# Reworked attention-to-expert tail: tensor-engine filler matmuls paced by semaphores, an earlier transpose of the second norm, and reordered routing weights

A Trainium2 kernel in raw Bass, reviewed for correctness before it was run.

## The reference

~~~python
import numpy as np
import jax
import jax.numpy as jnp
def _softmax(x, axis=-1):
    return jax.nn.softmax(x, axis=axis)
def _gelu(x):
    return jax.nn.gelu(x, approximate=True)
def _silu(x):
    return jax.nn.silu(x)
def _sigmoid(x):
    return jax.nn.sigmoid(x)
def _layernorm(x, axis=-1, eps=1e-05):
    m = jnp.mean(x, axis=axis, keepdims=True)
    v = jnp.var(x, axis=axis, keepdims=True)
    return (x - m) / jnp.sqrt(v + eps)
def _scatter_add(tgt, idx, src, axis=0):
    return tgt.at[idx].add(src)
def _segment_sum(src, seg, n):
    return jax.ops.segment_sum(src, seg, n)
kernel_name = 'mk_adaln_d1_jaxref_r8_3ce4e8'
def setup_inputs(seed: int=0):
    np.random.seed(seed)
    _w = jnp.asarray
    def _L0_attn_setup():
        import jax, jax.numpy as jnp
        import numpy as np
        B, S, D = (4, 256, 128)
        H = 16
        HD = D // H
        key = jax.random.key(seed)
        ks = jax.random.split(key, 5)
        x = jax.random.normal(ks[0], (B, S, D), dtype=jnp.float32)
        w_qkv = jax.random.normal(ks[1], (3 * D, D), dtype=jnp.float32) * (1.0 / np.sqrt(D))
        b_qkv = jax.random.normal(ks[2], (3 * D,), dtype=jnp.float32) * 0.01
        w_out = jax.random.normal(ks[3], (D, D), dtype=jnp.float32) * (1.0 / np.sqrt(D))
        b_out = jax.random.normal(ks[4], (D,), dtype=jnp.float32) * 0.01
        return {'x': x, 'w_qkv': w_qkv, 'b_qkv': b_qkv, 'w_out': w_out, 'b_out': b_out}
    _L0_attn_in = _L0_attn_setup()
    def _L0_ffn_setup():
        import jax, jax.numpy as jnp
        import numpy as np
        import math
        DMODEL = 128
        DFF = 512
        NUM_EXPERTS = 8
        TOPK = 2
        CAP_FACTOR = 1.25
        EPS = 1.1920929e-07
        def _trunc_normal(key, shape, fan_in, scale=1.0):
            std = scale * (1.0 / fan_in) ** 0.5
            return jax.random.truncated_normal(key, -2.0, 2.0, shape, jnp.float32) * std
        key = jax.random.key(seed)
        ks = jax.random.split(key, 5)
        return {'x': jax.random.normal(ks[0], (2, 256, DMODEL), jnp.float32), 'router_weight': _trunc_normal(ks[1], (NUM_EXPERTS, DMODEL), DMODEL), 'ff_pre_act_weight': _trunc_normal(ks[2], (NUM_EXPERTS, DFF, DMODEL), DMODEL), 'gate_weight': _trunc_normal(ks[3], (NUM_EXPERTS, DFF, DMODEL), DMODEL), 'ff_post_act_weight': _trunc_normal(ks[4], (NUM_EXPERTS, DMODEL, DFF), DFF)}
    _L0_ffn_in = _L0_ffn_setup()
    _L0_c = _w((lambda *s: np.random.randn(*s).astype(np.float32) * 0.05)(4, 128))
    _L0_wmod = _w((lambda *s: np.random.randn(*s).astype(np.float32) * 0.05)(128, 6 * 128) * 128 ** (-0.5))
    _d = {'L0_attn_x': _L0_attn_in['x'], 'L0_attn_w_qkv': _L0_attn_in['w_qkv'], 'L0_attn_b_qkv': _L0_attn_in['b_qkv'], 'L0_attn_w_out': _L0_attn_in['w_out'], 'L0_attn_b_out': _L0_attn_in['b_out'], 'L0_ffn_router_weight': _L0_ffn_in['router_weight'], 'L0_ffn_ff_pre_act_weight': _L0_ffn_in['ff_pre_act_weight'], 'L0_ffn_gate_weight': _L0_ffn_in['gate_weight'], 'L0_ffn_ff_post_act_weight': _L0_ffn_in['ff_post_act_weight'], 'L0_c': _L0_c, 'L0_wmod': _L0_wmod}
    _x0 = _d['L0_attn_x']
    _d['L0_attn_x'] = jax.random.normal(jax.random.fold_in(jax.random.key(seed), 1), (4, 1024, 128), dtype=_x0.dtype)
    del _x0
    return _d
def reference(L0_attn_x, L0_attn_w_qkv, L0_attn_b_qkv, L0_attn_w_out, L0_attn_b_out, L0_ffn_router_weight, L0_ffn_ff_pre_act_weight, L0_ffn_gate_weight, L0_ffn_ff_post_act_weight, L0_c, L0_wmod):
    def _L0_attn_ref(x, w_qkv, b_qkv, w_out, b_out):
        import jax, jax.numpy as jnp
        import numpy as np
        B, S, D = (4, 256, 128)
        H = 16
        HD = D // H
        b, s, d = x.shape
        qkv = x @ w_qkv.T + b_qkv
        q, k, v = jnp.split(qkv, 3, axis=2)
        q = q.reshape(b, s, H, HD).transpose(0, 2, 1, 3)
        k = k.reshape(b, s, H, HD).transpose(0, 2, 1, 3)
        v = v.reshape(b, s, H, HD).transpose(0, 2, 1, 3)
        att = jnp.einsum('bhqd,bhkd->bhqk', q, k) / np.sqrt(HD)
        causal = jnp.tril(jnp.ones((s, s), dtype=bool))
        att = jnp.where(causal[None, None], att, -jnp.inf)
        att = jax.nn.softmax(att, axis=-1)
        y = jnp.einsum('bhqk,bhkd->bhqd', att, v)
        y = y.transpose(0, 2, 1, 3).reshape(b, s, d)
        return y @ w_out.T + b_out
    def _L0_ffn_ref(x, router_weight, ff_pre_act_weight, gate_weight, ff_post_act_weight):
        import jax, jax.numpy as jnp
        import numpy as np
        import math
        DMODEL = 128
        DFF = 512
        NUM_EXPERTS = 8
        TOPK = 2
        CAP_FACTOR = 1.25
        EPS = 1.1920929e-07
        def _trunc_normal(key, shape, fan_in, scale=1.0):
            std = scale * (1.0 / fan_in) ** 0.5
            return jax.random.truncated_normal(key, -2.0, 2.0, shape, jnp.float32) * std
        orig_shape = x.shape
        h = x.reshape(-1, DMODEL)
        T = h.shape[0]
        logits = jnp.einsum('th,eh->te', h, router_weight)
        probs = jax.nn.softmax(logits.astype(jnp.float32), axis=-1)
        topk_probs, selected = jax.lax.top_k(probs, TOPK)
        topk_probs = topk_probs / jnp.maximum(topk_probs.sum(-1, keepdims=True), EPS)
        flat_tokens = jnp.repeat(jnp.arange(T), TOPK)
        flat_experts = selected.reshape(-1)
        flat_weights = topk_probs.reshape(-1)
        A = T * TOPK
        capacity = max(1, math.ceil(CAP_FACTOR * A / NUM_EXPERTS))
        weight_order = jnp.argsort(-flat_weights, stable=True)
        grouped_order = jnp.argsort(flat_experts[weight_order], stable=True)
        sort_order = weight_order[grouped_order]
        se = flat_experts[sort_order]
        st = flat_tokens[sort_order]
        sw = flat_weights[sort_order]
        counts = jnp.bincount(se, length=NUM_EXPERTS)
        offsets = jnp.cumsum(counts) - counts
        slot = jnp.arange(A) - offsets[se]
        keep = slot < capacity
        sw = jnp.where(keep, sw, 0.0)
        token_wsum = jnp.zeros(T, jnp.float32).at[st].add(sw)
        kept_w = sw / jnp.maximum(token_wsum[st], EPS)
        FC = NUM_EXPERTS * capacity
        dispatch = jnp.where(keep, se * capacity + slot, FC)
        expert_inputs = jnp.zeros((FC + 1, DMODEL), x.dtype).at[dispatch].set(h[st])
        expert_inputs = expert_inputs[:FC].reshape(NUM_EXPERTS, capacity, DMODEL)
        pre = jnp.einsum('ech,edh->ecd', expert_inputs, ff_pre_act_weight)
        gate = jnp.einsum('ech,edh->ecd', expert_inputs, gate_weight)
        expert_out = jnp.einsum('ecd,ehd->ech', pre * jax.nn.silu(gate), ff_post_act_weight)
        eo_flat = jnp.concatenate([expert_out.reshape(FC, DMODEL), jnp.zeros((1, DMODEL), x.dtype)], axis=0)
        updates = eo_flat[dispatch] * kept_w.astype(x.dtype)[:, None]
        out = jnp.zeros((T, DMODEL), x.dtype).at[st].add(updates)
        return out.reshape(orig_shape)
    x = L0_attn_x
    mod = (_silu(L0_c) @ L0_wmod).reshape(L0_c.shape[0], 6, 1, -1)
    sa, ca, ga, sb, cb, gb = (mod[:, 0], mod[:, 1], mod[:, 2], mod[:, 3], mod[:, 4], mod[:, 5])
    ga = (2 * (ga >= 0) - 1) * jnp.maximum(jnp.abs(ga), 0.25)
    gb = (2 * (gb >= 0) - 1) * jnp.maximum(jnp.abs(gb), 0.25)
    h = _layernorm(x, axis=-1) * (1 + ca) + sa
    x = x + ga * _L0_attn_ref(h, L0_attn_w_qkv, L0_attn_b_qkv, L0_attn_w_out, L0_attn_b_out)
    h = _layernorm(x, axis=-1) * (1 + cb) + sb
    x = x + gb * _L0_ffn_ref(h, L0_ffn_router_weight, L0_ffn_ff_pre_act_weight, L0_ffn_gate_weight, L0_ffn_ff_post_act_weight)
    return x
_drawn_inputs = setup_inputs
def setup_inputs(seed=0):
    import zlib
    import numpy as np
    out = dict(_drawn_inputs(seed))
    spreads = {}
    factors = {'L0_attn_b_qkv': 8.0, 'L0_attn_b_out': 8.0}
    for name, (base, spread) in spreads.items():
        noise = np.random.default_rng([zlib.crc32(name.encode()), seed]).standard_normal(out[name].shape)
        drawn = base * np.exp(spread * noise) if base else spread * noise
        out[name] = jnp.asarray(drawn.astype(out[name].dtype))
    for name, factor in factors.items():
        out[name] = (out[name] * factor).astype(out[name].dtype)
    return out
~~~

## The kernel before

This version passed the check below.

Parts that the change does not touch are left out, as marked.

~~~python
from contextlib import ExitStack
import concourse.bass as bass
from concourse import mybir
ALU = mybir.AluOpType
ACT = mybir.ActivationFunctionType
F32 = mybir.dt.float32
BF16 = mybir.dt.bfloat16
F32R = mybir.dt.float32r
I32 = mybir.dt.int32
AX = mybir.AxisListType
P = 128
NB, S, D = 4, 1024, 128
H, HD = 16, 8
GH = 4
NG = H // GH
NN = NB * NG
T = NB * S
NT = T // P
BT = S // P
NE, F = 8, 512
CAP = 1280
SLOTS = NE * CAP
ST = CAP // P
FC = F // P
CH = ((0, 4), (4, 4), (8, 2))
ROW = D + 2
EPS_LN = 1e-5
EPS = 1.1920929e-07
NEG = -1e30
FAR = 1048576.0
SCALE = float(HD) ** -0.5
QUNITS = [
# ... lines 33 to 42 left out
NQU = 2 * len(QUNITS)
KUNITS = [
# ... lines 45 to 54 left out
NK = len(KUNITS)
NKU = GH * NK
NP = 4
SENDS = {
# ... lines 59 to 64 left out
ROUTES = [(0, 2 * BT), (2 * BT, BT), (NT - BT, BT // 2), (NT - BT // 2, BT // 2)]
LAST_PACE = [0, 2, 4, 6, 8, 8, 9, 9]
NP2 = GH // 2
KR, KM = 48, 51
# ... lines 69 to 71 left out
MASKED = [any(diagonal(p) for p in kind) for kind in KUNITS]
NMASK = sum(MASKED)
QSTEP = [2 * u - 12 for u in range(NQU)]
EARLY = sum(q < 0 for q in QSTEP)
NSTEP, MSTEP = 23, 29
ROOM = (0, 1, 2, 0)
COMMON = {11: ("late_out",), 21: ("early_out",), MSTEP: ("maxima",)}
VSTEP = {9: 0, 11: 1, 15: 2, 21: 3, 23: 4, 27: 5, 31: 6, 35: 7}
FILLERS = [{}, {16: 1, 20: 1}, {}, {}]
FIRST_FILLERS = {0: 1, 2: 1, 4: 1, 6: 1, 8: 1}
LAST_FILLERS = {s: 1 for s in range(4, 36, 2)}
MIXED = [
# ... lines 84 to 98 left out
RINGS = [[ring(mix, m) for m in range(NG)] for mix in (False, True)]
# ... lines 100 to 102 left out
def build(nc, x, wqkvT, bqkv, bv, woT, bout, rT, w1T, wgT, w2T, cT, wmod, out):
    with ExitStack() as ctx:
        def sb(name, shape, dt=F32):
            return ctx.enter_context(nc.sbuf_tensor(name, shape, dt))
        def sem(name):
            return ctx.enter_context(nc.semaphore(name))
        def dram(name, shape, dt=F32):
            return nc.dram_tensor(name, shape, dt, kind="Internal").ap()
        k_parts = dram("k_parts", [NN, 2, 3, 16, S], BF16)
        q_parts = dram("q_parts", [NN, 2, 3, 16, S], BF16)
        slot_rows = dram("slot_rows", [SLOTS, ROW])
        sums = dram("sums", [T + CAP, D])
        xs = sb("xs", [P, NT, D])
        vals = sb("vals", [P, NN, BT, 32])
        ys = sb("ys", [P, 2 * CAP])
        modrow = sb("modrow", [P, NB, 4, D])
# ... lines 119 to 203 left out
        stack = attention.enter_context(nc.sbuf_tensor("stack", [P, 2 * NG * S], F32))
        prob_all = attention.enter_context(nc.sbuf_tensor("prob_all", [P, NP * GH * 512], F32))
# ... lines 206 to 229 left out
        NX = ST * ROW
# ... lines 231 to 237 left out
        psum = ctx.enter_context(nc.psum_tensor("psum", [P, 8, 512], F32))
# ... lines 239 to 258 left out
        pool_waited, act_waited, dve_waited = sem("pool_waited"), sem("act_waited"), sem("dve_waited")
        gates_folded, yT_mm, yT_ready, proj_mm, bias_in, x1_ready = (
            sem(n) for n in ("gates_folded", "yT_mm", "yT_ready", "proj_mm", "bias_in", "x1_ready"))
        n2_stats, n2_aggr, n2_step, rstd2_ready, h2_step, h2_ready, h2_kept, h2T_mm, h2T_ready = (
            sem(n) for n in ("n2_stats", "n2_aggr", "n2_step", "rstd2_ready", "h2_step", "h2_ready", "h2_kept",
                             "h2T_mm", "h2T_ready"))
        logit_mm, logit_ready, route_step, lg_shifted, exp_l, chosen, prefix_mm, prefix_read, idx_ready, scattered = (
            sem(n) for n in ("logit_mm", "logit_ready", "route_step", "lg_shifted", "exp_l", "chosen", "prefix_mm",
                             "prefix_read", "idx_ready", "scattered"))
        last_norm = sem("last_norm")
        iotas, rev_ready, dest_ready, dest_in = (sem(n) for n in ("iotas", "rev_ready", "dest_ready", "dest_in"))
        redo_ready, last_step, redo_step, chosen_part, chosen_mm, above_part, above_mm = (
            sem(n) for n in ("redo_ready", "last_step", "redo_step", "chosen_part", "chosen_mm", "above_part",
                             "above_mm"))
        bis_step, bis_part, bis_count, redo_prefix_in, redo_prefix_mm, redo_idx, redo_rows, resent, dispatched = (
            sem(n) for n in ("bis_step", "bis_part", "bis_count", "redo_prefix_in", "redo_prefix_mm", "redo_idx",
                             "redo_rows", "resent", "dispatched"))
        rows_in = [sem(f"rows_in{i}") for i in range(2)]
        weights_in = [sem(f"weights_in{i}") for i in range(2)]
# ... lines 278 to 289 left out
        QB = [0, 2]
        KB = [4, 5, 7]
        PV, MISC = 6, 7
        def bank_of(mix, m, user):
            return KB[RINGS[mix][m].index(user) % 3]
        def masks_before(kind):
            return sum(MASKED[:kind])
        @block.sync
        def _(sp):
# ... lines 299 to 385 left out
            for m in range(NG - 1):
                group(NB - 1, m, False)
            sp.wait_ge(k_scores, NN * NKU)
            sp.wait_ge(dispatched, 1)
            for q in range(2):
                load_rows(q, q)
# ... lines 392 to 413 left out
        def _(pool):
# ... lines 415 to 501 left out
            def second_deviation(b, half):
                pool.wait_ge(n2_step, b * 2 + half + 1)
                nc.gpsimd.tensor_tensor(rstd2[half][:], vpe2[half][:], mhalf[:, 0:4], ALU.pow
                                        ).then_inc(rstd2_ready, 1)
            def second_norm(b, half):
                c = b * 2 + half
                second_deviation(b, half)
                h = rows_of(b)[:, 0, 4 * half:4 * half + 4, 0:D]
                nc.gpsimd.tensor_tensor(h, xs[:, bass.ds(c * 4, 4), :],
                                        mv2[half][:, :, 0:1].to_broadcast([P, 4, D]), ALU.subtract
                                        ).then_inc(h2_step, 1)
                pool.wait_ge(rstd2_ready, c + 1)
                pool.wait_ge(h2_step, c * 3 + 1)
                nc.gpsimd.tensor_tensor(h, h, rstd2[half][:].unsqueeze(2).to_broadcast([P, 4, D]), ALU.mult
# ... lines 516 to 544 left out
            def scatter_ready(b, route, copies):
                pool.wait_ge(row_weights, route + 1)
                pool.wait_ge(idx_ready, route + 1)
                pool.wait_ge(h2_kept, copies)
                pool.wait_ge(dest_in, b + 1)
                pool.wait_ge(filled, 16 * NG)
                pool.sem_inc(pool_waited, 1)
            def scatter_rows(b, first, last):
                ids, t0 = ((idxb, 0), (idxb, BT), (last_idx, 0), (last_idx, BT))[b]
                for i in range(first, last):
                    t, k = divmod(i, 2)
                    nc.gpsimd.indirect_dma_start(
                        slot_rows, bass.IndirectOffsetOnAxis(ap=ids[:, k, t0 + t:t0 + t + 1], axis=0),
                        rows_of(b)[:, k, t, :], None, bounds_check=SLOTS - 1, oob_is_err=False).then_inc(scattered, 16)
            def group(b, m, last, mix):
                n = b * NG + m
                for kind in range(NK):
# ... lines 562 to 571 left out
                    if kind == 2:
                        if not last:
                            after(pool, pv_done, n * NK)
                            pool.sem_inc(pool_waited, 1)
# ... lines 576 to 597 left out
                    if n in SENDS and SENDS[n][kind]:
# ... lines 599 to 601 left out
                        for i in range(SENDS[n][kind]):
# ... lines 603 to 606 left out
                            begun[0] += 1
                    if last and kind >= 2:
                        if kind == 2:
                            pool.wait_ge(scattered, 2 * (32 * BT))
                            scatter_ready(NB - 2, 1, (NB - 1) * 4)
                        if not MASKED[kind]:
# ... lines 613 to 643 left out
            pool.wait_ge(h2_kept, NB * 4)
            pool.wait_ge(scattered, NB * 32 * BT)
            with pool.If(again > 0):
                pool.wait_ge(redo_idx, 3)
                for b in range(NB):
# ... lines 649 to 662 left out
                    pool.wait_ge(resent, (b + 1) * 32 * BT)
            pool.sem_inc(dispatched, 1)
            for half in range(2):
                scale_x1(NB - 1, half)
            low_weights(1, 1)
            def send(j, q, before_it, last):
                e = j * 2 + q
                after(pool, sent[1 - q], (before_it + q) * (16 * ST))
                for n, (s0, ns) in enumerate(CH):
                    if not last:
                        pool.wait_ge(y_ready, e * ST + s0 + ns)
                        pool.sem_inc(pool_waited, 1)
                    for st in range(s0, s0 + ns):
                        if last:
                            pool.wait_ge(y_ready, e * ST + st + 1)
                            pool.sem_inc(pool_waited, 1)
# ... lines 679 to 693 left out
        def _(pe):
# ... lines 695 to 799 left out
            def project_out(b, half, bank):
# ... lines 801 to 805 left out
                mm.then_inc(proj_mm, 1)
            def turn_h2(b, half, bank):
                pe.wait_ge(h2_ready, b * 2 + half + 1)
                for i in range(4):
# ... lines 810 to 819 left out
            def prefix_counts(route, bank):
# ... lines 821 to 825 left out
                nc.tensor.matmul(psum[:, bank, n:2 * n], onesb[:], m, start=True, stop=True).then_inc(prefix_mm, 1)
            def keep_clock(bank, count):
                for i in range(count):
                    nc.tensor.matmul(psum[:, bank, :].rearrange("p (a q) -> p a q", a=4), identb[:],
                                     onesb[:].unsqueeze(1).to_broadcast([P, 4, P]), start=True, stop=True)
            def group(b, m, first, more, mix):
                n = b * NG + m
                fillers = FIRST_FILLERS if first else LAST_FILLERS if n == NN - 1 else FILLERS[m] if mix else {}
                nxt = (m + 1) % NG
                p = b - 1
# ... lines 836 to 838 left out
                def absent(user):
                    return user == "none" or ((user == "late_out" and first) or (user == "maxima" and more == 0)
                                                or (user == "early_out" and n == NN - 1)
                                                or (user == "prefix" and b != 2))
                def take(user):
# ... lines 844 to 860 left out
                    elif slots[j] in ("added0", "added1"):
                        pe.wait_ge(x1_ready, p * 2 + 1 + (slots[j] == "added1"))
                    elif slots[j] in ("rows0", "rows1"):
                        pe.wait_ge(h2T_ready, p * 2 + 1 + (slots[j] == "rows1"))
                    elif slots[j] == "logits":
                        pe.wait_ge(logit_ready, p + 1)
                    else:
                        assert slots[j] == "prefix"
                        pe.wait_ge(prefix_read, p)
                    return KB[i % 3]
                for s in range(NKU):
                    ahead, u = divmod(s // 2 + EARLY, NQU)
# ... lines 873 to 877 left out
                    bank = take(s)
                    keep_clock(bank, fillers.get(s, 0))
                    key = key_piece(m, s, bank, 0)
                    if asked and s % 2 == 0:
# ... lines 882 to 894 left out
                        turn_y(p, half, take(f"heads{half}"))
                    if mix and m == 1 and s in (3, 13):
                        half = int(s == 13)
                        project_out(p, half, take(f"added{half}"))
                    if mix and m == 1 and s == 27:
                        turn_h2(p, 0, take("rows0"))
                    if mix and m == 2 and s == 7:
                        turn_h2(p, 1, take("rows1"))
                    if mix and m == 2 and s == 15:
                        route_logits(p * BT, BT, take("logits"))
                    if mix and m == 3 and s == 9 and b == 2:
                        prefix_counts(0, take("prefix"))
                    if n == NN - 1 and s == 7:
                        prefix_counts(1, 1)
                    if s == 11 and not first:
                        turn(2 * n, 1, take("late_out"))
                    if n == NN - 1 and s == 19:
                        turn(2 * n + 1, 0, 2)
                    if n < NN - 1 and s == 21:
                        turn(2 * n + 1, 0, take("early_out"))
                    if s == MSTEP and more > 0:
                        max_rows(n + 1, take("maxima"))
                    if n == NN - 1 and s == 22:
                        turn_y(b, 0, 0)
                    if n == NN - 1 and s == 25:
                        project_out(b, 0, 1)
                    if s == 5 and not first:
                        values(n - 1, m + 3, 8)
                    if s == 9:
                        after(pe, o_copied, 2 * n)
                    if s == 21:
                        pe.wait_ge(o_copied, 2 * n + 1)
                    if s in VSTEP:
                        values(n, m, VSTEP[s])
            pe.wait_ge(part_res, 4 * NB)
            pe.wait_ge(v_ready, 2 * NB)
            pe.wait_ge(staged[0], 192)
            pe.wait_ge(stacks_clear, 1)
            for u in range(NQU):
                query_unit(0, 0, u, u < 2)
            keep_clock(PV, 4)
            max_rows(0, MISC)
            pe.wait_ge(staged[1], 192)
            for u in range(EARLY):
                query_unit(1, 1, u, False)
                keep_clock(PV, 2)
            for m in range(NG):
                group(0, m, m == 0, 2, False)
            for b in range(1, NB - 1):
                for m in range(NG):
                    group(b, m, False, 2, True)
            for m in range(NG):
                group(NB - 1, m, False, min(2, NG - 1 - m), True)
            turn_h2(NB - 1, 0, 3)
            route_logits(NT - BT, 4, 2)
            values(NN - 1, NG - 1, 8)
            turn(2 * NN, 1, 0)
            turn_y(NB - 1, 1, 1)
            project_out(NB - 1, 1, 3)
            prefix_counts(2, 2)
            turn_h2(NB - 1, 1, 0)
            route_logits(NT - 4, 4, 1)
            prefix_counts(3, 3)
            pe.wait_ge(redo_ready, 1)
            again = pe.value_load(redo[0:1, 0:1], min_val=0, max_val=1)
            with pe.If(again > 0):
                with pe.Fori(0, 30) as i:
                    pe.wait_ge(bis_part, i + 1)
                    nc.tensor.matmul(psum[:, 0, 0:NE], onesb[:], part8[:], start=True, stop=True).then_inc(bis_count, 1)
                pe.wait_ge(above_part, 1)
                nc.tensor.matmul(psum[:, 3, 0:NE], onesb[:], part8[:], start=True, stop=True).then_inc(above_mm, 1)
                for k in range(2):
                    pe.wait_ge(redo_prefix_in, k + 1)
                    m = maskb[:].rearrange("p e t -> p (e t)")
                    nc.tensor.matmul(psum[:, 1 + k, 0:256], before[:], m, start=True, stop=True)
                    nc.tensor.matmul(psum[:, 1 + k, 256:512], onesb[:], m, start=True, stop=True
                                     ).then_inc(redo_prefix_mm, 1)
            def turn_rows(e, q, n):
                s0, ns = CH[n]
                if n < 2:
                    after(pe, x_low, e * 3 if n == 0 else e * 3 - 1)
                else:
                    pe.wait_ge(x_low, e * 3 + 1)
                for i in range(ns):
                    mm = nc.tensor.transpose(psum[:, n % 2, i * P:i * P + P], xr[q][:, s0 + i, 0:D], identf[:])
                mm.then_inc(rT_mm, 1)
            def split_product(out_ap, left, right):
                for i, (a, b) in enumerate(((0, 0), (0, 1), (1, 0))):
                    mm = nc.tensor.matmul(out_ap, left[a], right[b], start=i == 0, stop=i == 2)
                return mm
            def up(e, q, n):
                s0, ns = CH[n]
                for f in range(FC):
                    k = (e * 3 + n) * FC + f
                    for j, read, done in ((1, silu_ready, gate_mm), (0, hid_ready, up_mm)):
                        after(pe, read, k - 1)
# ... lines 991 to 995 left out
            def down(e, q, n, par):
                s0, ns = CH[n]
                pe.wait_ge(hid_ready, (e * 3 + n) * FC + FC)
                after(pe, y_ready, e * ST + (CH[1][0] + CH[1][1] - ST, 0, CH[0][1])[n])
                for i in range(ns):
                    for f in range(FC):
                        c = 2 * F + f * D
                        mm = nc.tensor.matmul(psum[:, 6 + par, i * P:i * P + P], hid[par][:, f, i * P:i * P + P],
                                              w_raw[q][:, c:c + D], start=f == 0, stop=f == FC - 1)
                mm.then_inc(down_mm, 1)
            def expert(j, q, last):
                e = j * 2 + q
                pe.wait_ge(w_low, e + 1)
                pe.wait_ge(x_low, e * 3 + 3)
                if last:
                    pe.wait_ge(w2_in[q], j * 16 + 16)
                    for n, par in enumerate((q, 1 - q, q)):
                        up(e, q, n)
                        down(e, q, n, par)
                    return
                up(e, q, 0)
                up(e, q, 1)
                pe.wait_ge(w2_in[q], j * 16 + 16)
                down(e, q, 0, q)
                up(e, q, 2)
                if not last:
                    pe.wait_ge(rows_in[1 - q], (j + q) * 16 + 16)
                    turn_rows(e + 1, 1 - q, 0)
                    turn_rows(e + 1, 1 - q, 1)
                down(e, q, 1, 1 - q)
                if not last:
                    turn_rows(e + 1, 1 - q, 2)
                down(e, q, 2, q)
            pe.wait_ge(rows_in[0], 16)
            for n in range(3):
                turn_rows(0, 0, n)
            for q in range(2):
                expert(0, q, False)
            with pe.Fori(1, NE // 2 - 1) as j:
                for q in range(2):
                    expert(j, q, False)
            for q in range(2):
                expert(NE // 2 - 1, q, q == 1)
        @block.scalar
        def _(act):
            def normalise(b, half):
                c = b * 2 + half
                after(act, xT_mm, c - 1)
                if half == 0:
                    act.wait_ge(ln_rstd, b * 2 + 2)
                for i in range(4):
                    k = 4 * half + i
                    ins = nc.scalar.activation(xn[half][:, i, :], xs[:, c * 4 + i, :], ACT.Identity,
                                               bias=offset[b % 2][:, k:k + 1], scale=rstd[b % 2][:, k:k + 1])
                ins.then_inc(ln_norm, 1)
            act.wait_ge(wmod_in, 32)
            nc.scalar.activation(et[:], ct[:], ACT.Exp, scale=-1.0).then_inc(exp_c, 1)
            for b in range(NB):
                act.wait_ge(modrow_mm, b + 1)
                nc.scalar.activation(modrow[:, b, 0:2, :], psum[:, b, 0:256], ACT.Copy).then_inc(modrow_copied, 1)
                nc.scalar.activation(modrow[:, b, 2:4, :], psum[:, b, 256:512], ACT.Copy).then_inc(modrow_copied, 1)
            for half in range(2):
                normalise(0, half)
            act.wait_ge(modcol_ready, 2)
            def modulate(b, half):
                act.wait_ge(xT_mm, b * 2 + half + 1)
# ... lines 1062 to 1085 left out
                        modulate(b + 1, half)
                    middle_parts(b, half)
            def max_copy(n, bank):
                act.wait_ge(mT_mm, n + 1)
                if not (isinstance(n, int) and n == 0):
                    act.wait_ge(m_rows, n * 32)
                nc.scalar.activation(mT[:], psum[:, bank, :].bitcast(BF16)[0:96, 0:P], ACT.Copy
                                     ).then_inc(mT_copied, 1)
            def out_copy(count, chunk, turned):
                act.wait_ge(pv_done, count)
                after(act, oT_mm, turned)
                nc.scalar.activation(osb[chunk][:], psum[:, PV, :], ACT.Copy).then_inc(o_copied, 1)
            def y_out(b, half, bank):
                act.wait_ge(yT_mm, b * 2 + half + 1)
                nc.scalar.activation(yT[half][:], psum[:, bank, :], ACT.Copy).then_inc(yT_ready, 1)
            def h2_out(b, half, bank):
                act.wait_ge(h2T_mm, b * 2 + half + 1)
                nc.scalar.activation(h2T[half], psum[:, bank, :], ACT.Copy).then_inc(h2T_ready, 1)
            def logits_exp(route):
                act.wait_ge(lg_shifted, route + 1)
                act.sem_inc(act_waited, 1)
                l0, nt = ROUTES[route][0] % (2 * BT), ROUTES[route][1]
                nc.scalar.activation(lg[:, l0:l0 + nt, :], lg[:, l0:l0 + nt, :], ACT.Exp).then_inc(exp_l, 1)
            def group(b, m, first, last, mix):
                n = b * NG + m
                for s in range(NKU):
                    kind, h = divmod(s, GH)
                    if h == 0:
                        if kind >= NP:
                            act.wait_ge(pv_done, n * NK + (4 if kind == 6 else kind - 3))
                        elif not first:
                            act.wait_ge(pv_done, n * NK + kind - 3)
                    act.wait_ge(k_scores, n * NKU + s + 1)
                    nc.scalar.activation(probs[(m + kind) % NP][:, h, :], psum[:, bank_of(mix, m, s), :],
                                         ACT.Exp, scale=SCALE).then_inc(exped, 1)
                    if s == 6 and not first:
                        out_copy(n * NK, 1, n * 2 - 2)
                    if s == (16 if last else 18):
                        out_copy(n * NK + 3, 0, n * 2 - 1)
                    if mix and m == 0 and s in (18, 28):
                        y_out(b - 1, s // 28, bank_of(mix, m, f"heads{s // 28}"))
                    if mix and m == 1 and s == 28:
                        h2_out(b - 1, 0, bank_of(mix, m, "rows0"))
                    if mix and m == 2 and s == 8:
                        h2_out(b - 1, 1, bank_of(mix, m, "rows1"))
                    if mix and m == 2 and s == 23 and b > 1:
                        logits_exp(b - 2)
                    if s == MSTEP and not last:
                        max_copy(n + 1, bank_of(mix, m, "maxima"))
                    if last and s == 23:
                        y_out(b, 0, 0)
            max_copy(0, MISC)
            for m in range(NG):
                group(0, m, m == 0, False, False)
            for b in range(1, NB - 1):
                for m in range(NG):
                    group(b, m, False, False, True)
            for m in range(NG):
                group(NB - 1, m, False, m == NG - 1, True)
            h2_out(NB - 1, 0, 3)
            logits_exp(2)
            out_copy(NN * NK, 1, NN * 2 - 2)
            def high_weights(e, q, k):
                act.wait_ge(weights_in[q], k * 32 + 32)
                act.sem_inc(act_waited, 1)
                nc.scalar.activation(w_h[q][:], w_raw[q][:, 0:2 * F], ACT.Copy).then_inc(w_high, 1)
            y_out(NB - 1, 1, 1)
            high_weights(0, 0, 0)
            h2_out(NB - 1, 1, 0)
            logits_exp(3)
            high_weights(1, 1, 0)
            def high_rows(e, q, n):
                s0, ns = CH[n]
                act.wait_ge(rT_mm, e * 3 + n + 1)
                nc.scalar.activation(x_h[q][:, s0 * P:(s0 + ns) * P], psum[:, n % 2, 0:ns * P], ACT.Copy
                                     ).then_inc(x_high, 1)
            def silu(e, n):
                ns = CH[n][1]
                for f in range(FC):
                    k = (e * 3 + n) * FC + f
                    after(act, hid_ready, k - 1)
                    act.wait_ge(gate_mm, k + 1)
                    nc.scalar.activation(sg[f % 2][:, 0:ns * P], psum[:, 3 + 2 * (f % 2), 0:ns * P], ACT.Silu
                                         ).then_inc(silu_ready, 1)
            def results_out(e, q, n, par):
                s0, ns = CH[n]
                act.wait_ge(down_mm, e * 3 + n + 1)
                for i in range(ns):
                    nc.scalar.activation(yo[q][:, s0 + i, :], psum[:, 6 + par, i * P:i * P + P], ACT.Copy,
                                         scale=weight_of[q][:, s0 + i:s0 + i + 1]).then_inc(y_ready, 1)
            def expert(j, q, last):
                e = j * 2 + q
                if last:
                    silu(e, 0)
                    act.wait_ge(sent[q], j * (16 * ST))
# ... lines 1181 to 1191 left out
                silu(e, 2)
                if not last:
                    high_rows(e + 1, 1 - q, 0)
                    high_rows(e + 1, 1 - q, 1)
                results_out(e, q, 1, 1 - q)
                if not last:
                    high_rows(e + 1, 1 - q, 2)
                results_out(e, q, 2, q)
# ... lines 1200 to 1211 left out
        def _(dve):
# ... lines 1213 to 1310 left out
            def add_attention(b, half, bank):
# ... lines 1312 to 1315 left out
                nc.vector.tensor_tensor(xv, psum[:, bank, :].rearrange("p (t d) -> p t d", t=4), xv,
                                        ALU.add).then_inc(x1_ready, 1)
            def second_stats(b, half):
                c = b * 2 + half
                dve.wait_ge(x1_ready, c + 1)
                dve.sem_inc(dve_waited, 1)
                for i in range(4):
                    ins = nc.vector.bn_stats(stats2[half][:, i, :], xs[:, bass.ds(c * 4 + i, 1), :])
                ins.then_inc(n2_stats, 1)
            def second_aggregates(b, half):
# ... lines 1326 to 1332 left out
                nc.vector.tensor_scalar(vpe2[half][:], mv2[half][:, :, 1], EPS_LN, None, ALU.add
                                        ).then_inc(n2_step, 1)
            steps = [0]
            def then(ins):
# ... lines 1337 to 1364 left out
            def shifted_logits(t0, nt):
                w = window(t0, nt)
                ready()
                nc.vector.tensor_tensor(lg[:, w, :], lg[:, w, :], te(m1b[:, w], nt), ALU.subtract).then_inc(lg_shifted, 1)
            def last_logits(count, t0, nt, bank):
                w = window(t0, nt)
                v = psum[:, bank, 0:nt * NE].rearrange("p (t e) -> p t e", t=nt)
                dve.wait_ge(logit_mm, count)
                then(nc.vector.tensor_reduce(m1b[:, w], v, AX.X, ALU.max))
                nc.vector.tensor_tensor(lg[:, w, :], v, te(m1b[:, w], nt), ALU.subtract).then_inc(lg_shifted, 1)
            def share_of(route):
                t0, nt = ROUTES[route]
                w = window(t0, nt)
                dve.wait_ge(exp_l, route + 1)
                then(nc.vector.tensor_reduce(smb[:, w], lg[:, w, :], AX.X, ALU.add))
                later(nc.vector.reciprocal(smb[:, w], smb[:, w]))
# ... lines 1381 to 1441 left out
            def weights_out(route):
# ... lines 1443 to 1452 left out
                ins.then_inc(row_weights, 1)
            def weights(route):
                weight_sums(route)
                weight_shares(route)
# ... lines 1457 to 1491 left out
            def indices(route, to):
                w = window(*ROUTES[route])
                ready()
                then(nc.vector.tensor_reduce(topb[:, 2:4, w], eqtv[:, :, w, :], AX.X, ALU.add))
                nc.vector.tensor_copy(to[:, :, w], topb[:, 2:4, w]).then_inc(idx_ready, 1)
            def slots(route, to):
                capped(route)
# ... lines 1499 to 1546 left out
            def last_group(s):
# ... lines 1548 to 1552 left out
                if s == 7:
                    weights(1)
                    ranks(1, 1)
                if s == 9:
                    slots(1, last_idx)
            def group(b, m, first, more, mix):
                n = b * NG + m
                p = b - 1
                for s in range(NKU):
# ... lines 1562 to 1568 left out
                    if not mix and s == 17:
                        nc.vector.reciprocal(rgate[:, m, :], modrow[:, m, 3, :]).then_inc(gate_inverse, 1)
                    if n == NN - 1:
                        last_group(s)
                    if s == 11 and not first:
# ... lines 1574 to 1576 left out
                    if s == 21:
                        if mix and m == 0:
                            dve.wait_ge(yT_mm, p * 2 + 1)
                        normed(n * 2 + 1, m, 0, 2 if n == NN - 1 else bank_of(mix, m, "early_out"))
                    if mix and m == 1 and s in (3, 13):
                        add_attention(p, s // 13, bank_of(mix, m, f"added{s // 13}"))
# ... lines 1583 to 1601 left out
            for u in range(EARLY):
                maximum(1, u)
            for m in range(NG):
                group(0, m, m == 0, 2, False)
            for b in range(1, NB - 1):
                for m in range(NG):
                    group(b, m, False, 2, True)
            for m in range(NG):
                group(NB - 1, m, False, min(2, NG - 1 - m), True)
            b = NB - 1
            def last_normed(half):
                c = b * 2 + half
                h = rows_of(b)[:, 0, 4 * half:4 * half + 4, 0:D]
                dve.wait_ge(rstd2_ready, c + 1)
                for i in range(4):
                    ins = nc.vector.tensor_scalar(h[:, i, :], xs[:, c * 4 + i, :], mv2[half][:, i, 0:1],
                                                  rstd2[half][:, i:i + 1], ALU.subtract, ALU.mult)
                ins.then_inc(last_norm, 1)
                dve.wait_ge(last_norm, 2 * half + 1)
                nc.vector.tensor_tensor(h, h, modrow[:, b:b + 1, 2, :].to_broadcast([P, 4, D]), ALU.mult
                                        ).then_inc(last_norm, 1)
                dve.wait_ge(last_norm, 2 * half + 2)
                nc.vector.tensor_tensor(h, h, modrow[:, b:b + 1, 1, :].to_broadcast([P, 4, D]), ALU.add
                                        ).then_inc(h2_ready, 1)
            add_attention(b, 0, 1)
            second_stats(b, 0)
            second_aggregates(b, 0)
            last_normed(0)
            last_logits(NB, *ROUTES[2], 2)
            first_choice(2)
            normed(NN * 2, NG - 1, 1, 0)
            second_choice(2)
            add_attention(b, 1, 3)
            second_stats(b, 1)
            second_aggregates(b, 1)
            ranks(2, 2)
            last_normed(1)
            weights(2)
            slots(2, last_idx)
            last_logits(NB + 1, *ROUTES[3], 1)
            first_choice(3)
            second_choice(3)
            weights(3)
            ranks(3, 3)
            slots(3, last_idx)
            last_steps = [0]
            def finish(ins):
                last_steps[0] += 1
                ins.then_inc(last_step, 1)
                dve.wait_ge(last_step, last_steps[0])
            finish(nc.vector.tensor_tensor(acc[:], used[:], caps[:], ALU.is_gt))
            nc.vector.tensor_reduce(redo[:], acc[:], AX.X, ALU.max).then_inc(redo_ready, 1)
            redo_steps = [0]
            def again_then(ins):
                redo_steps[0] += 1
                ins.then_inc(redo_step, 1)
                dve.wait_ge(redo_step, redo_steps[0])
            def counted(src, threshold, op):
                nc.vector.tensor_tensor(cmp_, src, threshold.unsqueeze(2).to_broadcast([P, NE, NT]), op
                                        ).then_inc(bis_step, 1)
            def prefix(k):
                dve.wait_ge(redo_prefix_mm, k + 1)
                tot = psum[:, 1 + k, 256:512]
                flat = [v.rearrange("p e t -> p (e t)") for v in (scan1, excl, rank)]
                again_then(nc.vector.tensor_tensor_scan(flat[0], onesf[:], tot, 0.0, ALU.mult, ALU.add))
                again_then(nc.vector.tensor_tensor(flat[1], tot, flat[0], ALU.subtract))
                again_then(nc.vector.tensor_tensor(rank, excl[:, :, 0:1].to_broadcast([P, NE, NT]), excl, ALU.subtract))
                again_then(nc.vector.tensor_tensor(flat[2], psum[:, 1 + k, 0:256], flat[2], ALU.add))
            dve.wait_ge(redo_ready, 1)
            again = dve.value_load(redo[0:1, 0:1], min_val=0, max_val=1)
# ... lines 1672 to 1748 left out
            def hidden(e, n, par):
                ns = CH[n][1]
                after(dve, down_mm, e * 3 + n - 1)
                for f in range(FC):
                    dve.wait_ge(silu_ready, (e * 3 + n) * FC + f + 1)
                    dve.wait_ge(up_mm, (e * 3 + n) * FC + f + 1)
                    nc.vector.tensor_tensor(hid[par][:, f, 0:ns * P], psum[:, 2 + 2 * (f % 2), 0:ns * P],
                                            sg[f % 2][:, 0:ns * P], ALU.mult).then_inc(hid_ready, 1)
            def expert(j, q, last):
                e = j * 2 + q
                hidden(e, 0, q)
                hidden(e, 1, 1 - q)
                hidden(e, 2, q)
                if not last:
                    low_rows(e + 1, 1 - q, 0)
                    low_rows(e + 1, 1 - q, 1)
# ... lines 1765 to 1783 left out
def kernel(L0_attn_x, L0_attn_w_qkv, L0_attn_b_qkv, L0_attn_w_out, L0_attn_b_out, L0_ffn_router_weight,
# ... lines 1785 to 1808 left out
    args = {n: nc.dram_tensor(n, a.shape, mybir.dt.from_np(a.dtype), kind="ExternalInput").ap()
            for n, a in arrays.items()}
    args["out"] = nc.dram_tensor("out", [NB, S, D], F32, kind="ExternalOutput").ap()
# ... lines 1812 to 1814 left out
~~~

## The change

The tensor engine idles between the last attention group and the first expert, so its clock drops. The change fills those gaps with dummy matmuls into a free PSUM bank, paced by waits on the semaphores of the norm, the routing and the row scatter. It also moves the first-half `turn_h2`/`h2_out` of the last batch into the last group's final step, and computes the weights of route 2 earlier on the vector engine to shorten the chain.

~~~diff
--- before.py
+++ after.py
@@ -923,8 +923,10 @@
                     if s == 9:
                         after(pe, o_copied, 2 * n)
                     if s == 21:
                         pe.wait_ge(o_copied, 2 * n + 1)
+                    if n == NN - 1 and s == 35:
+                        turn_h2(b, 0, 3)
                     if s in VSTEP:
                         values(n, m, VSTEP[s])
             pe.wait_ge(part_res, 4 * NB)
             pe.wait_ge(v_ready, 2 * NB)
@@ -944,18 +946,34 @@
                 for m in range(NG):
                     group(b, m, False, 2, True)
             for m in range(NG):
                 group(NB - 1, m, False, min(2, NG - 1 - m), True)
-            turn_h2(NB - 1, 0, 3)
             route_logits(NT - BT, 4, 2)
             values(NN - 1, NG - 1, 8)
+            keep_clock(KB[0], 3)
             turn(2 * NN, 1, 0)
+            keep_clock(KB[0], 2)
             turn_y(NB - 1, 1, 1)
+            keep_clock(KB[0], 3)
             project_out(NB - 1, 1, 3)
             prefix_counts(2, 2)
+            pe.wait_ge(x1_ready, NB * 2)
+            keep_clock(KB[0], 8)
+            pe.wait_ge(n2_step, NB * 2)
+            keep_clock(KB[0], 3)
+            pe.wait_ge(rstd2_ready, NB * 2)
+            keep_clock(KB[0], 4)
+            pe.wait_ge(last_norm, 3)
+            keep_clock(KB[0], 4)
             turn_h2(NB - 1, 1, 0)
+            keep_clock(KB[0], 2)
             route_logits(NT - 4, 4, 1)
+            pe.wait_ge(lg_shifted, 4)
+            keep_clock(KB[0], 2)
+            pe.wait_ge(exp_l, 4)
+            keep_clock(KB[0], 11)
             prefix_counts(3, 3)
+            pe.wait_ge(idx_ready, 4)
             pe.wait_ge(redo_ready, 1)
             again = pe.value_load(redo[0:1, 0:1], min_val=0, max_val=1)
             with pe.If(again > 0):
                 with pe.Fori(0, 30) as i:
@@ -1025,8 +1043,13 @@
                 down(e, q, 1, 1 - q)
                 if not last:
                     turn_rows(e + 1, 1 - q, 2)
                 down(e, q, 2, q)
+            for left in range(8, -1, -1):
+                pe.wait_ge(scattered, NB * 32 * BT - 16 * left)
+                keep_clock(KB[0], 4)
+            pe.wait_ge(dispatched, 1)
+            keep_clock(KB[0], 13)
             pe.wait_ge(rows_in[0], 16)
             for n in range(3):
                 turn_rows(0, 0, n)
             for q in range(2):
@@ -1114,8 +1137,10 @@
                         if kind >= NP:
                             act.wait_ge(pv_done, n * NK + (4 if kind == 6 else kind - 3))
                         elif not first:
                             act.wait_ge(pv_done, n * NK + kind - 3)
+                    if last and s == 35:
+                        h2_out(b, 0, 3)
                     act.wait_ge(k_scores, n * NKU + s + 1)
                     nc.scalar.activation(probs[(m + kind) % NP][:, h, :], psum[:, bank_of(mix, m, s), :],
                                          ACT.Exp, scale=SCALE).then_inc(exped, 1)
                     if s == 6 and not first:
@@ -1141,9 +1166,8 @@
                 for m in range(NG):
                     group(b, m, False, False, True)
             for m in range(NG):
                 group(NB - 1, m, False, m == NG - 1, True)
-            h2_out(NB - 1, 0, 3)
             logits_exp(2)
             out_copy(NN * NK, 1, NN * 2 - 2)
             def high_weights(e, q, k):
                 act.wait_ge(weights_in[q], k * 32 + 32)
@@ -1630,14 +1654,14 @@
             last_logits(NB, *ROUTES[2], 2)
             first_choice(2)
             normed(NN * 2, NG - 1, 1, 0)
             second_choice(2)
+            weights(2)
             add_attention(b, 1, 3)
             second_stats(b, 1)
             second_aggregates(b, 1)
             ranks(2, 2)
             last_normed(1)
-            weights(2)
             slots(2, last_idx)
             last_logits(NB + 1, *ROUTES[3], 1)
             first_choice(3)
             second_choice(3)
~~~

## The check

The check is the build for the chip, then a run in the instruction-level simulator with its race detector on. The run must end, and the outputs must be finite and agree with the reference within bounds. The ways it can end:

A. it passes
B. a data race: two accesses to the same memory (SBUF, PSUM or DRAM) that nothing orders, a PSUM bank conflict among them
C. a semaphore race: a wait that different increments can meet, or an increment or clear that is not ordered with a wait and can change what the wait sees
D. deadlock or hang: instructions wait on each other for ever, whether the build finds the cycle, the simulator stops, or the run times out
E. NaN or inf turns up in an output or on the way
F. wrong values: finite, but they differ from the reference by more than the check allows
G. a read of memory that was never written or still holds another tile's data, or an access out of bounds
H. the build refuses the kernel: no space, an operand or instruction that the hardware rules do not allow, or a check of the builder such as low-precision accumulation
I. the chip stops the program with an error

## The review, before the run

**Partial waits on `scattered` (least trusted).** The new loop is `for left in range(8, -1, -1): pe.wait_ge(scattered, NB * 32 * BT - 16 * left)`.
- The total is 4·32·8 = 1024, so the thresholds are 896, 912, …, 1008, 1024.
- The only increments come from `indirect_dma_start(...).then_inc(scattered, 16)` in `scatter_rows`. It issues its DMAs back to back, with no wait between them.
- With the last eight scatters in flight, a wait at 912 can be met by any one of them, or by parts of several. The Trainium skill's "DMA: Bandwidth & Descriptors" says each of 16 engines posts its own +1 and completion is not FIFO.
- 896 may be ambiguous too: `scatter_ready` does not wait for earlier scatters before the last half is issued.
- Only 1024 is unambiguous.
- The other visible DMA waits ask for everything issued so far: `wait_ge(scattered, 2 * (32 * BT))`, `staged[0], 192`, `weights_in[q], k * 32 + 32`. In-flight slots have separate semaphores: `sent[q]`, `rows_in[q]`, `staged[0/1]`.
- No data hangs on the partial waits, so values stay right. A detector of ambiguous waits need not care.

**Cycle through the moved `turn_h2`/`h2_out`.**
- PE reaches `turn_h2(b, 0, 3)` after `key_piece` 35, and ACT runs `h2_out(b, 0, 3)` before exp 35.
- `h2_ready` 7 needs DVE's `last_normed(0)`. That follows `project_out(b, 0, 1)` at s 25 and Pool's `rstd2_ready` 7.
- If Pool waits for exp 35 (a mask or pacing of kind 8) before `second_deviation(NB-1, 0)`, the loop closes. Those Pool lines are hidden.
- DVE's visible steps in this group need no score after s 21. `LAST_PACE` is flat at its end, which fits Pool being left free there. The risk is real but modest.

**Bank 4 (`KB[0]`) under the fillers.**
- Its last readers are the exps of the last group. `values(NN-1, NG-1, 8)` consumes the last probabilities before the first tail filler.
- Later tail work on PE uses banks 0 to 3, and the next user of bank 4 is PE's own `up`. Safe.
- `identb` and `onesb` must survive the attention buffers. `onesb` is already used in the redo path; the allocation of `identb` is hidden.

**Bank 3.** The last group has `more` = 0 and asks for no queries. `project_out(NB-1, 1, 3)` comes after `route_logits`, which needs `h2T_ready` from the ACT read. Safe.

**Other new PE waits.**
- `x1_ready` reaches 8, one per `add_attention`.
- `n2_step` and `rstd2_ready` reach 8, one per half.
- `last_norm` 3 is the first step of `last_normed(1)`.
- `lg_shifted`, `exp_l` and `idx_ready` reach 4, one per route.
- Each visible one has a single, in-order producing engine.
- `x1_ready` 8 follows `project_out(NB-1, 1, 3)`. `last_norm` 3 lies behind `ranks(2, 2)`, whose `prefix_counts(2, 2)` PE has already issued.
- `exp_l` 4 comes from ACT after `lg_shifted` 4 and does not need `prefix_counts(3, 3)`. No cycle.
- `dispatched` is raised once, after the redo block, and the PE redo precedes the wait.

**`weights(2)` moved.**
- It needs `exp_l` 3. ACT raises it in `logits_exp(2)` before `out_copy(NN * NK, ...)`, and DVE's `normed(NN * 2, ...)` already depends on that copy.
- Choice, weights, ranks, slots is the order that routes 1 and 3 already use, with separate token windows. `row_weights` still counts routes in order.

**Numerics, shapes, reads.** Fillers are the existing bf16 matmul form, started fresh, and nobody reads their result. No new operand form or buffer appears.

The partial DMA counts break the pattern kept by the visible code, and they meet the definition of a wait that different increments can satisfy.

A 32%, B 5%, C 50%, D 8%, E 0.5%, F 1.5%, G 1%, H 1.5%, I 0.5%.

Forecast: C

## The result

The version failed with a semaphore race.

~~~text
SemaphoreRace: PE (I-6916) waits for semaphore $183 scattered >= 896, which can be met by Pool (I-1167) (incremented it to 528), Pool (I-1170) (incremented it to 544), Pool (I-1175) (incremented it to 560), Pool (I-1178) (incremented it to 576), Pool (I-1183) (incremented it to 592), Pool (I-1186) (incremented it to 608), Pool (I-1191) (incremented it to 624), Pool (I-1194) (incremented it to 640), Pool (I-1204) (incremented it to 656), Pool (I-1215) (incremented it to 672), Pool (I-1218) (incremented it to 688), Pool (I-1221) (incremented it to 704), Pool (I-1224) (incremented it to 720), Pool (I-1227) (incremented it to 736), Pool (I-1230) (incremented it to 752), Pool (I-1233) (incremented it to 768), Pool (I-1248) (incremented it to 784), Pool (I-1251) (incremented it to 800), Pool (I-1254) (incremented it to 816), Pool (I-1257) (incremented it to 832), Pool (I-1260) (incremented it to 848), Pool (I-1263) (incremented it to 864), Pool (I-1266) (incremented it to 880), Pool (I-1269) (incremented it to 896) and also by Pool (I-1204) (incremented it to 656), Pool (I-1215) (incremented it to 672), Pool (I-1218) (incremented it to 688), Pool (I-1221) (incremented it to 704), Pool (I-1224) (incremented it to 720), Pool (I-1227) (incremented it to 736), Pool (I-1230) (incremented it [cut]
~~~

## The repair

A later version passed the same check. Against the failing version:

~~~diff
--- before.py
+++ after.py
@@ -967,18 +967,19 @@
             turn_h2(NB - 1, 1, 0)
             keep_clock(KB[0], 2)
             route_logits(NT - 4, 4, 1)
             pe.wait_ge(lg_shifted, 4)
             keep_clock(KB[0], 2)
             pe.wait_ge(exp_l, 4)
             keep_clock(KB[0], 11)
             prefix_counts(3, 3)
             pe.wait_ge(idx_ready, 4)
+            keep_clock(KB[0], 46)
             pe.wait_ge(redo_ready, 1)
             again = pe.value_load(redo[0:1, 0:1], min_val=0, max_val=1)
             with pe.If(again > 0):
                 with pe.Fori(0, 30) as i:
                     pe.wait_ge(bis_part, i + 1)
                     nc.tensor.matmul(psum[:, 0, 0:NE], onesb[:], part8[:], start=True, stop=True).then_inc(bis_count, 1)
                 pe.wait_ge(above_part, 1)
                 nc.tensor.matmul(psum[:, 3, 0:NE], onesb[:], part8[:], start=True, stop=True).then_inc(above_mm, 1)
                 for k in range(2):
@@ -1038,21 +1039,18 @@
                 up(e, q, 2)
                 if not last:
                     pe.wait_ge(rows_in[1 - q], (j + q) * 16 + 16)
                     turn_rows(e + 1, 1 - q, 0)
                     turn_rows(e + 1, 1 - q, 1)
                 down(e, q, 1, 1 - q)
                 if not last:
                     turn_rows(e + 1, 1 - q, 2)
                 down(e, q, 2, q)
-            for left in range(8, -1, -1):
-                pe.wait_ge(scattered, NB * 32 * BT - 16 * left)
-                keep_clock(KB[0], 4)
             pe.wait_ge(dispatched, 1)
             keep_clock(KB[0], 13)
             pe.wait_ge(rows_in[0], 16)
             for n in range(3):
                 turn_rows(0, 0, n)
             for q in range(2):
                 expert(0, q, False)
             with pe.Fori(1, NE // 2 - 1) as j:
                 for q in range(2):
~~~

## Which parts matter

Each of these was run through the same check:

- only the part of the repair at lines 976 to 976 (from `pe.wait_ge(redo_ready, 1)`) of the failing version: failed with a semaphore race, as before
- only the part of the repair at lines 1047 to 1049 (from `for left in range(8, -1, -1):`) of the failing version: passed the check

## Why

**The fault.** The cause is the loop added on PE:

`for left in range(8, -1, -1):`
`pe.wait_ge(scattered, NB * 32 * BT - 16 * left)`

With NB = 4 and BT = 8 the total is 1024. The nine waits ask for 896, 912, and so on up to 1008, then 1024. The message names the first of them, `scattered >= 896`, which is `left` = 8.

In the printed code `scattered` is raised only by Pool's `indirect_dma_start(...)` in `scatter_rows`, 16 at a time. One batch makes 2·BT = 16 such DMAs, so it adds 256.

Before the scatters of batch NB-2, Pool executes `pool.wait_ge(scattered, 2 * (32 * BT))`, a wait for 512. Up to there everything has landed. The two remaining batches are 32 DMAs, worth 512 more. `scatter_rows` has no wait between its DMAs, and the next printed wait on `scattered` is the one for `NB * 32 * BT`, after them all.

Reaching 896 from 512 takes (896 − 512) / 16 = 24 increments out of those 32. The first set in the message is exactly 24 entries, from 528 to 896. The second begins at 656, so it leaves out the eight entries 528 to 640. The text is cut, but 24 entries starting at 656 would end at 1024, so the set would trade the first eight scatters for the last eight.

The issue order on Pool does not decide between the two sets. The Trainium skill's "DMA: Bandwidth & Descriptors" says that DMAs through one queue are not ordered in completion, and that an intermediate count does not tell which bytes have landed. A PE instruction after this wait therefore cannot know which scatters are done. By the same arithmetic 912 to 1008 need 25 to 31 of the 32, which different subsets can supply. Only 1024 needs all 32.

**The repair.** Removing the loop cures the version, and the run of that part alone passed. The other part, `keep_clock(KB[0], 46)` before `pe.wait_ge(redo_ready, 1)`, failed as before when applied alone. It has nothing to do with the race; it adds fillers at another place.

This is more than silencing the check, because the order that the experts need never rested on the loop. SP executes `sp.wait_ge(dispatched, 1)` before its first `load_rows(q, q)`, and PE waits for `rows_in[0]` before its first `turn_rows`; PE also keeps its own `pe.wait_ge(dispatched, 1)`. Pool raises `dispatched` only after `pool.wait_ge(scattered, NB * 32 * BT)`, and after the redo block if that runs. The removed waits only paced `keep_clock(KB[0], 4)`, whose result nobody reads.

The remaining changes of the version stayed in the run that passed: the moved `turn_h2` and `h2_out`, the earlier `weights(2)`, the other `keep_clock` fillers, and the waits on `x1_ready`, `n2_step`, `rstd2_ready`, `last_norm`, `lg_shifted`, `exp_l`, `idx_ready` and `dispatched`. None of them is at fault.

**Not settled.** The runs do not show whether keeping only the trip with `left` = 0 would pass; the arithmetic says it should (not run). The full second set is not visible. No run shows the waits at 912 to 1008 being reported separately.

## On a chip

Probably only the checker objects: the count still rises to 1024, so the waits end, and an early or late release only shifts when the dummy matmuls of `keep_clock` run, while the real order comes through `dispatched`. This rests on the code; the skill's DMA page adds that a partial count on a shared semaphore would be unsafe if data were read behind it.

## The review in hindsight

The review was right, and the deciding step was to compare each threshold with what Pool can have in flight: "Only 1024 is unambiguous." It also saw that `scatter_rows` issues its DMAs without waits between them.

One step was too narrow. "With the last eight scatters in flight" understates the window, and so 896 was only "may be ambiguous too". The review itself quoted `wait_ge(scattered, 2 * (32 * BT))`, but as an example of the good pattern. Read as the last drain before the final two batches, it leaves 32 scatters open, of which 896 needs any 24. That would have made the first threshold ambiguous as far as the printed lines go, and not only perhaps.

The remark that a detector of ambiguous waits "need not care" that no data hangs on them was right, though the review still left 32% on a pass. The run reported the wait although only the pacing of filler work depends on it.

The cycle, bank and count suspicions were rightly closed or kept small, and the passing run bears that out.

## What to carry to other kernels

When a wait is added on a semaphore that several DMAs in flight share, find the last wait that drained it and count every DMA that can be issued after that wait and before the semaphore is drained again. Where nothing else orders them, a threshold that needs only some of them can be met by different subsets, because DMAs complete in no fixed order; the full count needs every one of them. This check reported such a wait even though only filler work depends on it. To pace filler by such DMAs, wait for a full count or for a flag that another engine raises after the full count, as `dispatched` does here.
